# Start-up of the LSTM residual kernel: order of the weight, input, bias and initial-state loads, and the semaphores that pace their preparation

A Trainium2 kernel in raw Bass, reviewed for correctness before it was run.

## The reference

~~~python
import numpy as np
import jax
import jax.numpy as jnp
def _softmax(x, axis=-1):
    return jax.nn.softmax(x, axis=axis)
def _gelu(x):
    return jax.nn.gelu(x, approximate=True)
def _silu(x):
    return jax.nn.silu(x)
def _sigmoid(x):
    return jax.nn.sigmoid(x)
def _layernorm(x, axis=-1, eps=1e-05):
    m = jnp.mean(x, axis=axis, keepdims=True)
    v = jnp.var(x, axis=axis, keepdims=True)
    return (x - m) / jnp.sqrt(v + eps)
def _scatter_add(tgt, idx, src, axis=0):
    return tgt.at[idx].add(src)
def _segment_sum(src, seg, n):
    return jax.ops.segment_sum(src, seg, n)
kernel_name = 'mk_cond_resid_d1_seqx_r4_6d75ab'
def setup_inputs(seed: int=0):
    np.random.seed(seed)
    _w = jnp.asarray
    def _rec_inputs():
        import jax
        import jax.numpy as jnp
        _rk = jax.random.key(seed)
        x = -0.000125 + 0.9999 * jax.random.normal(jax.random.fold_in(_rk, 1), (4, 512, 256), jnp.float32)
        _lenS = 512 - jax.random.randint(jax.random.fold_in(_rk, 7), (4,), 0, max(1, 512 // 4) + 1, jnp.int32)
        _lenS2 = 512 - jax.random.randint(jax.random.fold_in(_rk, 8), (4,), 0, max(1, 512 // 4) + 1, jnp.int32)
        cond_1024 = -0.00493535 + 1.00056 * jax.random.normal(jax.random.fold_in(_rk, 11), (4, 256), jnp.float32)
        return (x, cond_1024)
    x, cond_1024 = _rec_inputs()
    def _L0_cond_setup():
        import jax, jax.numpy as jnp
        import numpy as np
        D = 256
        H = 256
        N = 64
        T = 128
        def _lstm(x, h0, Wx, Wh, b):
            xW = jnp.einsum('ntd,dk->tnk', x, Wx) + b
            c0 = jnp.zeros_like(h0)
            Hdim = h0.shape[1]
            def step(carry, xw_t):
                prev_h, prev_c = carry
                a = xw_t + prev_h @ Wh
                i = jax.nn.sigmoid(a[:, 0:Hdim])
                f = jax.nn.sigmoid(a[:, Hdim:2 * Hdim])
                o = jax.nn.sigmoid(a[:, 2 * Hdim:3 * Hdim])
                g = jnp.tanh(a[:, 3 * Hdim:4 * Hdim])
                next_c = f * prev_c + i * g
                next_h = o * jnp.tanh(next_c)
                return ((next_h, next_c), next_h)
            _, hs = jax.lax.scan(step, (h0, c0), xW)
            return jnp.transpose(hs, (1, 0, 2))
        key = jax.random.key(seed)
        k1, k2, k3, k4 = jax.random.split(key, 4)
        x = jax.random.normal(k1, (N, T, D), dtype=jnp.float32)
        h0 = jax.random.normal(k2, (N, H), dtype=jnp.float32)
        Wx = jax.random.normal(k3, (D, 4 * H), dtype=jnp.float32) / np.sqrt(D)
        Wh = jax.random.normal(k4, (H, 4 * H), dtype=jnp.float32) / np.sqrt(H)
        b = jnp.zeros((4 * H,), dtype=jnp.float32)
        return {'x': x, 'h0': h0, 'Wx': Wx, 'Wh': Wh, 'b': b}
    _L0_cond_all = _L0_cond_setup()
    _L0_cond_in = {k: v for k, v in _L0_cond_all.items() if k in ('Wx', 'Wh', 'b')}
    del _L0_cond_all
    return {'x': x, 'cond_1024': cond_1024, 'L0_cond_Wx': _L0_cond_in['Wx'], 'L0_cond_Wh': _L0_cond_in['Wh'], 'L0_cond_b': _L0_cond_in['b']}
def reference(x, cond_1024, L0_cond_Wx, L0_cond_Wh, L0_cond_b):
    import jax
    import jax.numpy as jnp
    def _L0_cond_ref(x, h0, Wx, Wh, b):
        import jax, jax.numpy as jnp
        import numpy as np
        D = 256
        H = 256
        N = 64
        T = 128
        def _lstm(x, h0, Wx, Wh, b):
            xW = jnp.einsum('ntd,dk->tnk', x, Wx) + b
            c0 = jnp.zeros_like(h0)
            Hdim = h0.shape[1]
            def step(carry, xw_t):
                prev_h, prev_c = carry
                a = xw_t + prev_h @ Wh
                i = jax.nn.sigmoid(a[:, 0:Hdim])
                f = jax.nn.sigmoid(a[:, Hdim:2 * Hdim])
                o = jax.nn.sigmoid(a[:, 2 * Hdim:3 * Hdim])
                g = jnp.tanh(a[:, 3 * Hdim:4 * Hdim])
                next_c = f * prev_c + i * g
                next_h = o * jnp.tanh(next_c)
                return ((next_h, next_c), next_h)
            _, hs = jax.lax.scan(step, (h0, c0), xW)
            return jnp.transpose(hs, (1, 0, 2))
        return _lstm(x, h0, Wx, Wh, b)
    x = x + _L0_cond_ref(x, cond_1024, L0_cond_Wx, L0_cond_Wh, L0_cond_b)
    return x
_drawn_inputs = setup_inputs
def setup_inputs(seed=0):
    import zlib
    import numpy as np
    out = dict(_drawn_inputs(seed))
    spreads = {'L0_cond_b': (0.0, 0.1)}
    factors = {}
    for name, (base, spread) in spreads.items():
        noise = np.random.default_rng([zlib.crc32(name.encode()), seed]).standard_normal(out[name].shape)
        drawn = base * np.exp(spread * noise) if base else spread * noise
        out[name] = jnp.asarray(drawn.astype(out[name].dtype))
    for name, factor in factors.items():
        out[name] = (out[name] * factor).astype(out[name].dtype)
    return out
~~~

## The kernel before

This version passed the check below.

~~~python
import concourse.bass as bass
from concourse import mybir
from contextlib import ExitStack
def lstm_residual_kernel(nc: bass.Bass, x: bass.AP, cond: bass.AP, w_x: bass.AP, w_h: bass.AP, bias: bass.AP,
                         out: bass.AP):
    f32 = mybir.dt.float32
    ACT = mybir.ActivationFunctionType
    ALU = mybir.AluOpType
    N, T, D = x.shape
    Q, M, R = 4, 2, 32
    QD = M * R
    STEPS = R // N
    I, F, O, G = range(4)
    NG = 4
    IFG = (I, F, G)
    IC, OC = len(IFG) * R, M * R
    GC = M * IC + OC
    O_COLUMNS = slice(M * IC, GC)
    CHUNKS = T // STEPS
    DMA = 16
    PIECES = [(b, slice(c * GC // 2, (c + 1) * GC // 2)) for b in range(M) for c in range(2)]
    FIRST_PIECE_AT = 2
    ctx = ExitStack()
    with ctx:
        def sb(name, shape):
            return ctx.enter_context(nc.sbuf_tensor(name, shape, f32))
        def ps(name, shape):
            return ctx.enter_context(nc.psum_tensor(name, shape, f32))
        def sem(name):
            return ctx.enter_context(nc.semaphore(name))
        wx_raw = sb("wx_raw", [128, M, NG * D])
        wh_raw = sb("wh_raw", [128, M, NG * D])
        wx = sb("wx", [128, M, Q, GC])
        wh = sb("wh", [128, M, Q, GC])
        bias_raw = sb("bias_raw", [128, NG, QD])
        bias_rows = sb("bias_rows", [128, GC])
        ident = sb("ident", [128, 128])
        h0_rows = sb("h0_rows", [128, QD])
        table_probe = sb("table_probe", [128, 2])
        h0_units = sb("h0_units", [128, QD])
        x_next = sb("x_next", [128, QD])
        x_units = sb("x_units", [128, QD])
        x_here = sb("x_here", [128, QD])
        x_part = sb("x_part", [128, GC])
        acts = [sb(f"acts{m}", [128, len(IFG) + 1, N]) for m in range(M)]
        tanh_o = sb("tanh_o", [128, M, N])
        prods = [sb(f"prods{m}", [128, 2, N]) for m in range(M)]
        h_units = sb("h_units", [128, M, STEPS, N])
        h_rows = sb("h_rows", [128, QD])
        y_rows = sb("y_rows", [128, QD])
        gates = [[ps(f"gates{b}{m}", [128, 512]) for m in range(M)] for b in range(2)]
        gates_o = ps("gates_o", [128, 512])
        x_acc = ps("x_acc", [128, 512])
        cell_bank = [ps(f"cell_bank{m}", [128, 512]) for m in range(M)]
        turned = [cell_bank[m][:, 0:IC] for m in range(M)]
        tanh_c = [cell_bank[m][:, IC:IC + N] for m in range(M)]
        o_turned = cell_bank[0][:, GC // 2:GC // 2 + OC]
        loaded_w = sem("loaded_w")
        loaded_small = sem("loaded_small")
        zeroed = sem("zeroed")
        ident_zeroed = sem("ident_zeroed")
        ident_made = sem("ident_made")
        weights_made = sem("weights_made")
        h0_turned = sem("h0_turned")
        x_next_loaded = sem("x_next_loaded")
        x_turned = sem("x_turned")
        x_here_loaded = sem("x_here_loaded")
        x_acc_done = sem("x_acc_done")
        x_part_made = sem("x_part_made")
        injected = sem("injected")
        h_turned_back = sem("h_turned_back")
        y_made = sem("y_made")
        y_stored = sem("y_stored")
        gates_o_done = sem("gates_o_done")
        o_turn_done = sem("o_turn_done")
        gates_done = [sem(f"gates_done{m}") for m in range(M)]
        gates_turned = [sem(f"gates_turned{m}") for m in range(M)]
        acts_done = [sem(f"acts_done{m}") for m in range(M)]
        prods_done = [sem(f"prods_done{m}") for m in range(M)]
        c_done = [sem(f"c_done{m}") for m in range(M)]
        tanh_done = [sem(f"tanh_done{m}") for m in range(M)]
        h_done = [sem(f"h_done{m}") for m in range(M)]
        block = ctx.enter_context(nc.Block())
        def x_quadrant(ap, t0, q):
            return ap[:, bass.ds(t0, STEPS), q * QD:(q + 1) * QD].rearrange("n t c -> t n c")
        @block.sync
        def _(sp):
            for q in range(Q):
                rows = slice(q * R, (q + 1) * R)
                sp.dma_start(x_next[rows, :], x_quadrant(x, 0, q)).then_inc(x_next_loaded, DMA)
            for raw, w in ((wx_raw, w_x), (wh_raw, w_h)):
                for b in range(M):
                    sp.dma_start(raw[:, b, :],
                                 w.rearrange("(q b r) c -> b q r c", q=Q, b=M)[b]).then_inc(loaded_w, DMA)
            def load_next(chunk):
                sp.wait_ge(x_turned, chunk)
                for q in range(Q):
                    sp.dma_start(x_next[q * R:(q + 1) * R, :],
                                 x_quadrant(x, chunk * STEPS, q)).then_inc(x_next_loaded, DMA)
            def load_here(chunk):
                for q in range(Q):
                    sp.dma_start(x_here[q * R:(q + 1) * R, :],
                                 x_quadrant(x, chunk * STEPS, q)).then_inc(x_here_loaded, DMA)
            def store(chunk):
                sp.wait_ge(y_made, chunk + 1)
                for q in range(Q):
                    sp.dma_start(x_quadrant(out, chunk * STEPS, q),
                                 y_rows[q * R:(q + 1) * R, :]).then_inc(y_stored, DMA)
                sp.wait_ge(y_stored, (chunk + 1) * (Q * DMA))
            load_next(1)
            load_here(0)
            with sp.Fori(0, CHUNKS - 2) as k:
                load_next(k + 2)
                store(k)
                load_here(k + 1)
            store(CHUNKS - 2)
            load_here(CHUNKS - 1)
            store(CHUNKS - 1)
        @block.gpsimd
        def _(pool):
            nc.gpsimd.memset(ident[:], 0.0).then_inc(ident_zeroed, 1)
            pool.wait_ge(ident_zeroed, 1)
            nc.gpsimd.affine_select(out=ident[:], in_=ident[:], compare_op=ALU.not_equal, fill=1.0, base=0,
                                    pattern=[[-1, 128]], channel_multiplier=1).then_inc(ident_made, 1)
        @block.scalar
        def _(act):
            act.wait_ge(zeroed, 1)
            for q in range(Q):
                act.dma_start(h0_rows[q * R:q * R + N, :], cond[:, q * QD:(q + 1) * QD]).then_inc(loaded_small, DMA)
                act.dma_start(bias_raw[q * R:(q + 1) * R, :, :],
                              bias.rearrange("(g q c) -> q g c", g=NG, q=Q)[q:q + 1, :, :].broadcast_to(
                                  [R, NG, QD])).then_inc(loaded_small, DMA)
            nc.scalar.activation(table_probe[:, 1:2], table_probe[:, 0:1], ACT.Tanh)
            with act.Fori(0, T, STEPS) as t0:
                for t in range(STEPS):
                    for m in range(M):
                        act.wait_ge(gates_turned[m], t0 + (t + 1))
                        nc.scalar.activation(acts[m][:, 0:len(IFG), :],
                                             turned[m].rearrange("p (g c) -> p g c", g=len(IFG))[:, :, 0:N],
                                             ACT.Tanh).then_inc(acts_done[m], 1)
                    act.wait_ge(o_turn_done, t0 + (t + 1))
                    nc.scalar.activation(tanh_o[:], o_turned.rearrange("p (m c) -> p m c", m=M)[:, :, 0:N],
                                         ACT.Tanh)
                    for m in range(M):
                        act.wait_ge(c_done[m], t0 + (t + 1))
                        nc.scalar.activation(tanh_c[m], acts[m][:, len(IFG), :], ACT.Tanh,
                                             scale=0.5).then_inc(tanh_done[m], 1)
        @block.vector
        def _(dve):
            nc.vector.memset(table_probe[:], 0.0)
            nc.vector.memset(h0_rows[:], 0.0).then_inc(zeroed, 1)
            for m in range(M):
                nc.vector.memset(acts[m][:], 0.0)
                for b in range(2):
                    nc.vector.memset(gates[b][m][:, 0:IC], 0.0)
            nc.vector.memset(gates_o[:, 0:OC], 0.0).then_inc(zeroed, 1)
            dve.wait_ge(loaded_small, 2 * Q * DMA)
            nc.vector.transpose(h0_units[:], h0_rows[:]).then_inc(h0_turned, 1)
            dve.wait_ge(h0_turned, 1)
            for m in range(M):
                nc.vector.tensor_scalar(h_units[:, m, STEPS - 1, :], h0_units[:, m * R:m * R + N],
                                        2.0, None, ALU.mult).then_inc(h_done[m], 1)
            dve.wait_ge(x_next_loaded, Q * DMA)
            nc.vector.transpose(x_units[:], x_next[:]).then_inc(x_turned, 1)
            def permute(made, raw, factor):
                for g, gate in enumerate(IFG):
                    half = 1.0 if gate == G else 0.5
                    nc.vector.tensor_scalar(
                        made[:, :, 0:M * IC].rearrange("p q (m c) -> p q m c", m=M)[:, :, :, g * R:(g + 1) * R],
                        raw[:, gate, :, :].rearrange("p q (m r) -> p q m r", m=M), half * factor, None, ALU.mult)
                return nc.vector.tensor_scalar(made[:, :, O_COLUMNS], raw[:, O, :, :], 0.5 * factor, None, ALU.mult)
            permute(bias_rows[:].rearrange("p (q c) -> p q c", q=1), bias_raw[:].rearrange("p g (q c) -> p g q c", q=1),
                    1.0)
            dve.wait_ge(loaded_w, 2 * M * DMA)
            for raw, made, factor in ((wx_raw, wx, 1.0), (wh_raw, wh, 0.5)):
                for b in range(M):
                    last = permute(made[:, b, :, :], raw[:, b, :].rearrange("p (g q c) -> p g q c", g=NG, q=Q), factor)
                last.then_inc(weights_made, 1)
            def make_x_part(chunk):
                dve.wait_ge(x_acc_done, chunk + 1)
                nc.vector.tensor_tensor(x_part[:], x_acc[:, 0:GC], bias_rows[:], ALU.add).then_inc(x_part_made, 1)
            dve.wait_ge(weights_made, 2)
            make_x_part(0)
            def turn_back(chunk):
                for m in range(M):
                    dve.wait_ge(h_done[m], chunk * STEPS + (STEPS + 1))
                nc.vector.transpose(h_rows[:], h_units[:].rearrange("p m t n -> p (m t n)")).then_inc(h_turned_back, 1)
            def residual(chunk):
                dve.wait_ge(h_turned_back, chunk + 1)
                dve.wait_ge(x_here_loaded, (chunk + 1) * (Q * DMA))
                nc.vector.scalar_tensor_tensor(out=y_rows[:], in0=h_rows[:], scalar=0.5, in1=x_here[:],
                                               op0=ALU.mult, op1=ALU.add).then_inc(y_made, 1)
            def step(chunk, t, first, ahead):
                now = chunk * STEPS + (t + 1)
                if not first and t == 0:
                    turn_back(chunk - 1)
                if not first and t == 1:
                    residual(chunk - 1)
                if ahead and t == 2:
                    dve.wait_ge(x_next_loaded, (chunk + 2) * (Q * DMA))
                    nc.vector.transpose(x_units[:], x_next[:]).then_inc(x_turned, 1)
                if ahead and t == STEPS - 1:
                    dve.wait_ge(injected, now)
                    make_x_part(chunk + 1)
                def turn(m):
                    dve.wait_ge(gates_done[m], now)
                    nc.vector.transpose(turned[m], gates[t % 2][m][:, 0:IC]).then_inc(gates_turned[m], 1)
                def product(m):
                    dve.wait_ge(acts_done[m], now)
                    nc.vector.scalar_tensor_tensor(out=prods[m][:], in0=acts[m][:, 0:2, :], scalar=1.0,
                                                   in1=acts[m][:, 2:4, :], op0=ALU.add,
                                                   op1=ALU.mult).then_inc(prods_done[m], 1)
                def cell(m):
                    dve.wait_ge(prods_done[m], now)
                    nc.vector.scalar_tensor_tensor(out=acts[m][:, len(IFG), :], in0=prods[m][:, 1, :], scalar=0.5,
                                                   in1=prods[m][:, 0, :], op0=ALU.mult,
                                                   op1=ALU.add).then_inc(c_done[m], 1)
                def turn_o():
                    dve.wait_ge(gates_o_done, now)
                    nc.vector.transpose(o_turned, gates_o[:, 0:OC]).then_inc(o_turn_done, 1)
                def hidden(m):
                    dve.wait_ge(tanh_done[m], now)
                    nc.vector.scalar_tensor_tensor(out=h_units[:, m, t, :], in0=tanh_o[:, m, :], scalar=1.0,
                                                   in1=tanh_c[m], op0=ALU.add,
                                                   op1=ALU.mult).then_inc(h_done[m], 1)
                turn(0)
                turn(1)
                product(0)
                turn_o()
                cell(0)
                product(1)
                cell(1)
                hidden(0)
                hidden(1)
            for t in range(STEPS):
                step(0, t, True, True)
            with dve.Fori(1, CHUNKS - 1) as k:
                for t in range(STEPS):
                    step(k, t, False, True)
            for t in range(STEPS):
                step(CHUNKS - 1, t, False, False)
            turn_back(CHUNKS - 1)
            residual(CHUNKS - 1)
        @block.tensor
        def _(pe):
            def x_product(b, columns, chunk):
                opens = (b, columns) == PIECES[0]
                if opens:
                    pe.wait_ge(x_turned, chunk + 1)
                for q in range(Q):
                    last = nc.tensor.matmul(x_acc[q * R:(q + 1) * R, columns], x_units[:, b * R:(b + 1) * R],
                                            wx[:, b, q, columns], start=opens, stop=b == M - 1,
                                            tile_position=(0, q * R), skip_group_check=True)
                if (b, columns) == PIECES[-1]:
                    last.then_inc(x_acc_done, 1)
            def targets(t):
                return [(gates[t % 2][m], slice(m * IC, (m + 1) * IC)) for m in range(M)] + [(gates_o, O_COLUMNS)]
            def inject(t, before=None):
                for bank, columns in targets(t):
                    if bank is gates_o and before is not None:
                        pe.wait_ge(o_turn_done, before)
                    for q in range(Q):
                        at = q * R + t * N
                        last = nc.tensor.matmul(bank[q * R:q * R + N, 0:columns.stop - columns.start],
                                                ident[:, at:at + N], x_part[:, columns], start=True, stop=False,
                                                tile_position=(0, q * R))
                last.then_inc(injected, 1)
            def step(chunk, t, ahead):
                now = chunk * STEPS + (t + 1)
                first, second, both_o = targets(t)
                def recur(b, target):
                    bank, columns = target
                    for q in range(Q):
                        last = nc.tensor.matmul(bank[q * R:q * R + N, 0:columns.stop - columns.start],
                                                h_units[:, b, (t - 1) % STEPS, :], wh[:, b, q, columns],
                                                start=False, stop=b == M - 1, tile_position=(0, q * R))
                    return last
                pe.wait_ge(h_done[0], now)
                recur(0, first)
                recur(0, second)
                pe.wait_ge(h_done[1], now)
                recur(1, first).then_inc(gates_done[0], 1)
                recur(1, second).then_inc(gates_done[1], 1)
                recur(0, both_o)
                recur(1, both_o).then_inc(gates_o_done, 1)
                if t == STEPS - 1 and ahead:
                    pe.wait_ge(x_part_made, chunk + 2)
                if t < STEPS - 1 or ahead:
                    inject((t + 1) % STEPS, now)
                if ahead and 0 <= t - FIRST_PIECE_AT < len(PIECES):
                    x_product(*PIECES[t - FIRST_PIECE_AT], chunk + 1)
            pe.wait_ge(weights_made, 2)
            pe.wait_ge(zeroed, 2)
            for piece in PIECES:
                x_product(*piece, 0)
            pe.wait_ge(ident_made, 1)
            pe.wait_ge(x_part_made, 1)
            inject(0)
            with pe.Fori(0, CHUNKS - 1) as k:
                for t in range(STEPS):
                    step(k, t, True)
            for t in range(STEPS):
                step(CHUNKS - 1, t, False)
_INS = ['x', 'cond_1024', 'L0_cond_Wx', 'L0_cond_Wh', 'L0_cond_b']
def kernel(**inputs):
    import numpy as _np
    import concourse.bacc as _bacc
    from concourse import mybir as _mybir
    from concourse.bass_utils import run_bass_kernel_spmd as _run
    nc = _bacc.Bacc("TRN2", target_bir_lowering=False, num_devices=1)
    arrays, args = {}, []
    for name in _INS:
        a = _np.ascontiguousarray(inputs[name])
        arrays[f"in_{name}_dram"] = a
        args.append(nc.dram_tensor(f"in_{name}_dram", a.shape, _mybir.dt.from_np(a.dtype), kind="ExternalInput").ap())
    shape = inputs["x"].shape
    args.append(nc.dram_tensor("out_dram", shape, _mybir.dt.float32, kind="ExternalOutput").ap())
    lstm_residual_kernel(nc, *args)
    r = _run(nc, [arrays], core_ids=[0])
    return r.results[0]["out_dram"]
~~~

## The change

The change shortens the prologue before the first time step. Input weights are loaded and permuted first, so the tensor engine can begin the first x projection while the vector engine still prepares the bias, the initial state and the recurrent weights. The shared counters `loaded_w`, `loaded_small` and `weights_made` are split, so that each consumer waits only for the data it needs. The bias loads also start at once, without waiting for the memset of `h0_rows`.

~~~diff
--- before.py
+++ after.py
@@ -54,14 +54,18 @@
         cell_bank = [ps(f"cell_bank{m}", [128, 512]) for m in range(M)]
         turned = [cell_bank[m][:, 0:IC] for m in range(M)]
         tanh_c = [cell_bank[m][:, IC:IC + N] for m in range(M)]
         o_turned = cell_bank[0][:, GC // 2:GC // 2 + OC]
-        loaded_w = sem("loaded_w")
-        loaded_small = sem("loaded_small")
+        wx_loaded = [sem(f"wx_loaded{b}") for b in range(M)]
+        wh_loaded = [sem(f"wh_loaded{b}") for b in range(M)]
+        bias_loaded = sem("bias_loaded")
+        h0_loaded = sem("h0_loaded")
         zeroed = sem("zeroed")
         ident_zeroed = sem("ident_zeroed")
         ident_made = sem("ident_made")
-        weights_made = sem("weights_made")
+        wx_made = sem("wx_made")
+        wh_made = sem("wh_made")
+        bias_made = sem("bias_made")
         h0_turned = sem("h0_turned")
         x_next_loaded = sem("x_next_loaded")
         x_turned = sem("x_turned")
         x_here_loaded = sem("x_here_loaded")
@@ -84,15 +88,15 @@
         def x_quadrant(ap, t0, q):
             return ap[:, bass.ds(t0, STEPS), q * QD:(q + 1) * QD].rearrange("n t c -> t n c")
         @block.sync
         def _(sp):
+            def load_weights(raw, w, loaded):
+                for b in range(M):
+                    sp.dma_start(raw[:, b, :], w.rearrange("(q b r) c -> b q r c", q=Q, b=M)[b]).then_inc(loaded[b], DMA)
+            load_weights(wx_raw, w_x, wx_loaded)
             for q in range(Q):
-                rows = slice(q * R, (q + 1) * R)
-                sp.dma_start(x_next[rows, :], x_quadrant(x, 0, q)).then_inc(x_next_loaded, DMA)
-            for raw, w in ((wx_raw, w_x), (wh_raw, w_h)):
-                for b in range(M):
-                    sp.dma_start(raw[:, b, :],
-                                 w.rearrange("(q b r) c -> b q r c", q=Q, b=M)[b]).then_inc(loaded_w, DMA)
+                sp.dma_start(x_next[q * R:(q + 1) * R, :], x_quadrant(x, 0, q)).then_inc(x_next_loaded, DMA)
+            load_weights(wh_raw, w_h, wh_loaded)
             def load_next(chunk):
                 sp.wait_ge(x_turned, chunk)
                 for q in range(Q):
                     sp.dma_start(x_next[q * R:(q + 1) * R, :],
@@ -123,14 +127,15 @@
             nc.gpsimd.affine_select(out=ident[:], in_=ident[:], compare_op=ALU.not_equal, fill=1.0, base=0,
                                     pattern=[[-1, 128]], channel_multiplier=1).then_inc(ident_made, 1)
         @block.scalar
         def _(act):
+            for q in range(Q):
+                act.dma_start(bias_raw[q * R:(q + 1) * R, :, :],
+                              bias.rearrange("(g q c) -> q g c", g=NG, q=Q)[q:q + 1, :, :].broadcast_to(
+                                  [R, NG, QD])).then_inc(bias_loaded, DMA)
             act.wait_ge(zeroed, 1)
             for q in range(Q):
-                act.dma_start(h0_rows[q * R:q * R + N, :], cond[:, q * QD:(q + 1) * QD]).then_inc(loaded_small, DMA)
-                act.dma_start(bias_raw[q * R:(q + 1) * R, :, :],
-                              bias.rearrange("(g q c) -> q g c", g=NG, q=Q)[q:q + 1, :, :].broadcast_to(
-                                  [R, NG, QD])).then_inc(loaded_small, DMA)
+                act.dma_start(h0_rows[q * R:q * R + N, :], cond[:, q * QD:(q + 1) * QD]).then_inc(h0_loaded, DMA)
             nc.scalar.activation(table_probe[:, 1:2], table_probe[:, 0:1], ACT.Tanh)
             with act.Fori(0, T, STEPS) as t0:
                 for t in range(STEPS):
                     for m in range(M):
@@ -153,34 +158,37 @@
                 nc.vector.memset(acts[m][:], 0.0)
                 for b in range(2):
                     nc.vector.memset(gates[b][m][:, 0:IC], 0.0)
             nc.vector.memset(gates_o[:, 0:OC], 0.0).then_inc(zeroed, 1)
-            dve.wait_ge(loaded_small, 2 * Q * DMA)
-            nc.vector.transpose(h0_units[:], h0_rows[:]).then_inc(h0_turned, 1)
-            dve.wait_ge(h0_turned, 1)
-            for m in range(M):
-                nc.vector.tensor_scalar(h_units[:, m, STEPS - 1, :], h0_units[:, m * R:m * R + N],
-                                        2.0, None, ALU.mult).then_inc(h_done[m], 1)
-            dve.wait_ge(x_next_loaded, Q * DMA)
-            nc.vector.transpose(x_units[:], x_next[:]).then_inc(x_turned, 1)
             def permute(made, raw, factor):
                 for g, gate in enumerate(IFG):
                     half = 1.0 if gate == G else 0.5
                     nc.vector.tensor_scalar(
                         made[:, :, 0:M * IC].rearrange("p q (m c) -> p q m c", m=M)[:, :, :, g * R:(g + 1) * R],
                         raw[:, gate, :, :].rearrange("p q (m r) -> p q m r", m=M), half * factor, None, ALU.mult)
                 return nc.vector.tensor_scalar(made[:, :, O_COLUMNS], raw[:, O, :, :], 0.5 * factor, None, ALU.mult)
-            permute(bias_rows[:].rearrange("p (q c) -> p q c", q=1), bias_raw[:].rearrange("p g (q c) -> p g q c", q=1),
-                    1.0)
-            dve.wait_ge(loaded_w, 2 * M * DMA)
-            for raw, made, factor in ((wx_raw, wx, 1.0), (wh_raw, wh, 0.5)):
+            def permute_matrix(made, raw, factor, loaded, done):
                 for b in range(M):
+                    dve.wait_ge(loaded[b], DMA)
                     last = permute(made[:, b, :, :], raw[:, b, :].rearrange("p (g q c) -> p g q c", g=NG, q=Q), factor)
-                last.then_inc(weights_made, 1)
+                last.then_inc(done, 1)
+            permute_matrix(wx, wx_raw, 1.0, wx_loaded, wx_made)
+            dve.wait_ge(x_next_loaded, Q * DMA)
+            nc.vector.transpose(x_units[:], x_next[:]).then_inc(x_turned, 1)
+            dve.wait_ge(bias_loaded, Q * DMA)
+            permute(bias_rows[:].rearrange("p (q c) -> p q c", q=1),
+                    bias_raw[:].rearrange("p g (q c) -> p g q c", q=1), 1.0).then_inc(bias_made, 1)
+            dve.wait_ge(h0_loaded, Q * DMA)
+            nc.vector.transpose(h0_units[:], h0_rows[:]).then_inc(h0_turned, 1)
+            dve.wait_ge(h0_turned, 1)
+            for m in range(M):
+                nc.vector.tensor_scalar(h_units[:, m, STEPS - 1, :], h0_units[:, m * R:m * R + N],
+                                        2.0, None, ALU.mult).then_inc(h_done[m], 1)
+            permute_matrix(wh, wh_raw, 0.5, wh_loaded, wh_made)
             def make_x_part(chunk):
                 dve.wait_ge(x_acc_done, chunk + 1)
                 nc.vector.tensor_tensor(x_part[:], x_acc[:, 0:GC], bias_rows[:], ALU.add).then_inc(x_part_made, 1)
-            dve.wait_ge(weights_made, 2)
+            dve.wait_ge(bias_made, 1)
             make_x_part(0)
             def turn_back(chunk):
                 for m in range(M):
                     dve.wait_ge(h_done[m], chunk * STEPS + (STEPS + 1))
@@ -288,13 +296,14 @@
                 if t < STEPS - 1 or ahead:
                     inject((t + 1) % STEPS, now)
                 if ahead and 0 <= t - FIRST_PIECE_AT < len(PIECES):
                     x_product(*PIECES[t - FIRST_PIECE_AT], chunk + 1)
-            pe.wait_ge(weights_made, 2)
-            pe.wait_ge(zeroed, 2)
+            pe.wait_ge(wx_made, 1)
             for piece in PIECES:
                 x_product(*piece, 0)
             pe.wait_ge(ident_made, 1)
+            pe.wait_ge(zeroed, 2)
+            pe.wait_ge(wh_made, 1)
             pe.wait_ge(x_part_made, 1)
             inject(0)
             with pe.Fori(0, CHUNKS - 1) as k:
                 for t in range(STEPS):
~~~

## The check

The check is the build for the chip, then a run in the instruction-level simulator with its race detector on. The run must end, and the outputs must be finite and agree with the reference within bounds. The ways it can end:

A. it passes
B. a data race: two accesses to the same memory (SBUF, PSUM or DRAM) that nothing orders, a PSUM bank conflict among them
C. a semaphore race: a wait that different increments can meet, or an increment or clear that is not ordered with a wait and can change what the wait sees
D. deadlock or hang: instructions wait on each other for ever, whether the build finds the cycle, the simulator stops, or the run times out
E. NaN or inf turns up in an output or on the way
F. wrong values: finite, but they differ from the reference by more than the check allows
G. a read of memory that was never written or still holds another tile's data, or an access out of bounds
H. the build refuses the kernel: no space, an operand or instruction that the hardware rules do not allow, or a check of the builder such as low-precision accumulation
I. the chip stops the program with an error

## The review, before the run

Only the prologue changes; the steady-state loops keep their code. The question is what the old coarse waits, chiefly `weights_made >= 2`, ordered implicitly.

**Weights.** SP issues two `wx_raw` loads on `wx_loaded[0]` and `wx_loaded[1]`, 16 each. DVE waits `loaded[b], DMA` before it permutes slice b. While slice 0 is read, the load of slice 1 may still be in flight, but `raw[:, 0, :]` and `raw[:, 1, :]` are disjoint 4 KiB ranges of a partition. One semaphore per load means no partial count can stand in for another. `wx_made` rises on the last permute of b=1. DVE completes in order, so this covers b=0, as `weights_made` did before. PE waits `wx_made, 1` before it reads `wx`.

**Recurrent weights.** `wh` is now written while PE may be in `x_product`, which reads only `wx` and `x_units` and writes `x_acc`. The first reader of `wh` is `recur`, after `pe.wait_ge(wh_made, 1)`. Safe.

**x_units and x_next.** DVE waits for `Q * DMA` = 64, all four first loads. `load_next(1)` is held by `x_turned >= 1`, so no later increment can help meet 64. PE's opening piece waits `x_turned, chunk + 1`. The overwrite of `x_units` at chunk 0, t=2 comes after `make_x_part(0)`, which waits `x_acc_done >= 1`. Safe.

**Bias.** This place deserves the least trust. `bias_rows` is written and read on the same engine, and the old order came from `weights_made >= 2`, which is gone. Its replacement is `.then_inc(bias_made, 1)` on the last of the four permute instructions, with `dve.wait_ge(bias_made, 1)` before `make_x_part(0)`. The wait closes the read-after-write for every later use too. `bias_raw` is never memset and its four loads cover all 128 partitions, so issuing them before `zeroed` conflicts with nothing. The wait is 64 for four loads of 16.

**Initial state.** The `h0_rows` loads still follow `act.wait_ge(zeroed, 1)`, so they land after the memset. DVE waits `h0_loaded` 64, transposes, waits `h0_turned`, then writes `h_units` with `h_done[m]` at 1. PE's step 0 waits for exactly 1. The unused rows are zero from the memset.

**PSUM.** Four gate banks, `gates_o`, `x_acc` and two cell banks make eight. PE now runs `x_product` before its explicit `zeroed >= 2` wait, but `x_acc` is not memset. `wx_made` also follows all the memsets in DVE order. `inject(0)`, the first write to the gate banks, comes after `pe.wait_ge(zeroed, 2)`. DVE reads `x_acc` only after `x_acc_done`. No bank is shared at the wrong time. The start flag on `PIECES[0]` and the accumulation after it are unchanged.

**Deadlock.** SP issues wx, x and wh loads unconditionally before its first wait on `x_turned`. DVE's prologue waits before the one on `x_acc_done` need only those loads, ACT's loads and DVE's own earlier work. ACT's one early wait needs the second DVE memset. PE needs `wx_made` and `x_turned`, both produced before DVE blocks on `x_acc_done`. PE then waits for `ident_made`, `zeroed`, `wh_made` and `x_part_made`, and none of these depends on later PE work. There is no cycle.

**Build and numerics.** There are 38 semaphores against the 256 on the core, of which some are reserved. Access patterns and DMA shapes are the same expressions as before. `permute` returns the instruction, so `.then_inc` on it is valid. No reference to the deleted semaphores remains. Factors are unchanged (1.0 for `wx` and bias, 0.5 for `wh`), so the results should match the earlier version.

Chances: A 95%, B 2%, C 0.5%, D 0.5%, E 0.3%, F 0.5%, G 0.5%, H 0.6%, I 0.1%.

Forecast: A

## The result

The version passed the check.

## Why

The version passed, so the build, the run and the race detector accepted the new order. No run with a part left out is shown. The statements about slips below are read from the code and are not run.

**Shares of a load.** The old code waited once for all four weight loads, `dve.wait_ge(loaded_w, 2 * M * DMA)` = 64. In the new code the wait before slice b names that slice's load alone. It can do so because each slice has its own semaphore: `.then_inc(loaded[b], DMA)` against `dve.wait_ge(loaded[b], DMA)`, 16 from one load against 16. Keeping one semaphore and waiting for 16, then 32, would have been the slip. Part of the second load's increments could then help meet the first wait. `bias_loaded` and `h0_loaded` each count four loads, but each is waited on only at the full 64, so sharing is sound there. Waiting for 64 on the old `loaded_small`, which counted both kinds, would not have been.

**bias_rows.** DVE writes it with four permute instructions and later reads it in `make_x_part`. In the version before, DVE's wait on its own later work, after those writes and before the read, was `dve.wait_ge(weights_made, 2)`. The new one is `dve.wait_ge(bias_made, 1)`, with the increment on the last permute. There is also a second cover. The h0 transpose now comes after the bias permutes, and DVE waits for `h0_turned` before it writes `h_units`. With DVE finishing in order, that wait also vouches for the bias. Dropping `bias_made` and, with `wx` and the x transpose still first, putting the h0 block ahead of the bias would have left the same-engine read with no semaphore wait to order it: `x_acc_done` comes from PE work that needs only `wx` and `x_units`, both made before the bias.

**h0_rows.** A memset and four DMAs write it. `act.wait_ge(zeroed, 1)` still stands above these loads; only the bias loads moved above it. `bias_raw` has no memset, so its loads need no such wait. Moving the h0 loads up with them would have let the memset race with the loaded state.

**wx and wh on PE.** `pe.wait_ge(wx_made, 1)` precedes the first `x_product`, and `pe.wait_ge(wh_made, 1)` precedes the first step. DVE order covers both again: the increment of `x_turned`, for which the opening piece waits, follows the `wx` permutes, and that of `x_part_made` follows the `wh` permutes. While DVE makes `wh`, PE reads only `wx` and `x_units` and writes `x_acc`.

**x_next.** The first wait needs 64 and exactly four loads have been issued by then, since `load_next(1)` waits for `x_turned` at 1. That value appears only after the transpose has read `x_next`.

**PSUM.** `x_acc` has its own bank and no memset. DVE's memsets write the gate banks first; PE first writes them in `inject(0)`, after `pe.wait_ge(zeroed, 2)`.

**No cycle.** DVE reaches its wait on `x_acc_done` only after it has given out `wx_made`, `x_turned`, `bias_made`, `h_done` and `wh_made`. PE needs only the first two to raise `x_acc_done`.

The evidence does not settle whether the prologue became faster, nor which of the overlapping waits could be removed.

## On a chip

The pass gives no time on a chip, so whether the earlier start of the x projection saves anything is open. Several waits also let one increment on the last permute vouch for the permutes before it; the Trainium skill's PSUM page calls VectorE's queue strict FIFO, but no chip run of this kernel is shown.

## The review in hindsight

The review forecast the pass correctly. The main step was to ask what the deleted `weights_made >= 2` wait had ordered on DVE itself, and to find its replacement for `bias_rows` in `bias_made`. The per-slice check, "no partial count can stand in for another", was the other point that mattered, and it compared 16 against 16 with one load per semaphore.

There is one loose phrase and one small omission. The review calls `inject(0)` the first write to the gate banks; it is PE's first write, after DVE's memsets. The review also treats `bias_made` as the thing that closes the read-after-write and calls this the place of least trust. The new code order already puts the bias permutes ahead of the h0 transpose, and `dve.wait_ge(h0_turned, 1)` follows it. By the same in-order argument the review used for `wx_made`, the place was covered twice. The h0 loads, which hang on the single line `act.wait_ge(zeroed, 1)` in a block whose neighbours had just been moved above it, were more exposed. The review did check that line and found it in place.

## What to carry to other kernels

When a coarse wait is split into finer ones, list everything the old wait ordered, including reads and writes on the waiting engine itself; the Trainium skill's VectorE page warns that two consecutive DVE instructions do not by themselves make a read-after-write safe. A wait for part of a group of DMAs that are in flight together needs its own semaphore, because the skill's DMA page shows that a later load's early increments can fill an earlier load's count. When loads are moved ahead of a wait, check for each one whether something else, such as a memset, still writes or reads its target.
